# A change to a kernel

A Trainium2 kernel in raw Bass. Each change is traced through the code before it is run; then its result is given, and at the end why.

## The inputs

From the reference program:

~~~python
kernel_name = 'mk_metaformer_d1_conv_nchw128_r2_715e45'
~~~

The reference program's inputs, by name, type and shape:

~~~text
x: float32 [8, 64, 96, 96]
L0_conv_qkv_w: float32 [96, 32]
L0_conv_lepe_w: float32 [32, 1, 3, 3]
L0_conv_bias_table: float32 [49, 8]
L0_ffn_router_w: float32 [64, 8]
L0_ffn_router_b: float32 [8]
L0_ffn_expert_w: float32 [8, 64, 64]
L0_ffn_expert_b: float32 [8, 64]
~~~

## The kernel

This version passes the check below. Parts that the changes do not touch are left out, as marked.

~~~python
from contextlib import ExitStack
import numpy as np
import concourse.bass as bass
from concourse import mybir
FP32 = mybir.dt.float32
BF16 = mybir.dt.bfloat16
ALU = mybir.AluOpType
ACT = mybir.ActivationFunctionType
AX = mybir.AxisListType
B, C, H, W = 8, 64, 96, 96
CH = C // 2
HEADS, HD = 8, 4
SP = 4
TOK = SP * SP
E = 8
ROLL = 2
STRIPS = H // SP
SPX = SP * W
WIN = W // SP
UW = 8
UNITS = WIN // UW
PAIRED = WIN // 2
UPAIR = UW // 2
HALFW = W // 2
UPX = UW * TOK
KEYS = 4 * TOK
UK = UW * KEYS
TSLOT = 2 * UNITS
TBLK = SPX // 128
GE = 2 * E
N_UNIT, N_STRIP, N_TILE = B * STRIPS * UNITS, B * STRIPS, B * STRIPS // 2
IMT = STRIPS // 2
LN1_EPS, LN2_EPS = 1e-6, 1e-5
LAG = dict(
    centre=0, variance=1, store_xn=2, load_strips=9, value=11, query_key=12,
    spread_k=13, turn_v=14, place_bias=15, spread_v=17, score=16, shift=17,
    turn_p=19, product=20, divide=23,
    store_z=24, load_halo=29, load_tile=33, conv=34, y_first=37, y_second=38, y_third=38, tile_sum=39, tile_variance=40, router=41, logits=44,
    take_logits=44, gates=45, gap_exp=46, turn_gates=47, pair_yn=47, store_gates=48, spread_gates=49,
    expert_bias=52, products=53, experts=54, tile_out=56)
PERIOD = STRIPS * UNITS
DEPTH = LAG["tile_out"]
HEAD = -(-DEPTH // PERIOD) * PERIOD
PAIRS = E // 2
PRODUCT_AT = {(0, 1): 0, (1, 0): 1, (1, 1): 2, (2, 0): 3}
EXPERT_AT = {(0, 0): 0, (1, 0): 1, (1, 1): 2, (2, 0): 3}
SIDES = (0, -1, 1)
HALO = 2 * SP + 2
BOTH, ROLLED, PLAIN = 0, 1, 2
def conv_rows(t):
    rows = [[(0, 2 * SP, BOTH)], [(0, 2 * SP, BOTH)]]
    if t == 0:
        rows = [[(0, 1, ROLLED), (1, 2, BOTH), (2, 3, PLAIN), (3, 2 * SP, BOTH)],
                [(0, 1, BOTH), (1, 2, PLAIN), (2, 2 * SP, BOTH)]]
    if t == IMT - 1:
        rows[1] = [(0, 2 * SP - 1, BOTH), (2 * SP - 1, 2 * SP, ROLLED)]
    return rows
class Slot:
    def __init__(self, number, turn=None):
        self.n, self.turn = number, turn
    def _item(self, lag, span, total):
        at = self.n - LAG[lag]
        if self.turn is None and not 0 <= at // span < total:
            return None
        k = at // span
        return (k if self.turn is None else self.turn * (PERIOD // span) + k), k
    def unit(self, lag):
        return self._item(lag, 1, N_UNIT)
    def strip(self, lag):
        return self._item(lag, UNITS, N_STRIP) if (self.n - LAG[lag]) % UNITS == 0 else None
    def in_strip(self, lag):
        got = self._item(lag, UNITS, N_STRIP)
        return got and (*got, (self.n - LAG[lag]) % UNITS)
    def tile(self, lag):
        return self._item(lag, TSLOT, N_TILE) if (self.n - LAG[lag]) % TSLOT == 0 else None
    def in_tile(self, lag):
        got = self._item(lag, TSLOT, N_TILE)
        return got and (*got, (self.n - LAG[lag]) % TSLOT)
    def image(self, r, per_image):
        return r // per_image if self.turn is None else self.turn + r // per_image
    def later(self, residue, least):
        assert self.turn is None or residue >= least
        return residue >= least
def strips_to(s, count):
    return min(count, N_STRIP) if s.turn is None else count
def tiles_to(s, count):
    return min(count, N_TILE) if s.turn is None else count
def units_to(s, count):
    return min(count, N_UNIT) if s.turn is None else count
def pipeline(eng, body):
    turns = (N_UNIT - HEAD) // PERIOD - 1
    for n in range(HEAD):
        body(Slot(n))
    with eng.Fori(0, turns) as turn:
        for n in range(HEAD, HEAD + PERIOD):
            body(Slot(n, turn))
    for n in range(HEAD + turns * PERIOD, N_UNIT + DEPTH + 1):
        body(Slot(n))
def _constants():
# ... lines 100 to 103 left out
    parts = {
# ... lines 105 to 110 left out
        "rank": np.tile(E - np.arange(E), (128, 1)),
# ... lines 112 to 115 left out
def _place(parts):
    at, cols = {}, 0
    for name, a in parts.items():
        at[name] = (cols, a.shape[1])
        cols += a.shape[1]
    return at, cols
CONSTS = _constants()
TABLE_AT, TABLE_COLS = _place({**CONSTS, "wq": CONSTS["ident"], "wk": CONSTS["ident"], "wv": CONSTS["ident"],
# ... lines 124 to 128 left out
def tile_channels():
    return [half * CH + h * HEADS + a * 4 + m for m in range(4) for half in range(2) for h in range(HD) for a in range(2)]
def lay_tile(x):
    parts = x[:, tile_channels()].reshape(B, C, IMT, 2 * SP, 2, HALFW)
    return np.ascontiguousarray(parts.transpose(0, 2, 4, 1, 3, 5)).reshape(B, IMT, 128, SPX)
def unlay(out):
    parts = out.reshape(B, IMT, 2, C, 2 * SP, HALFW).transpose(0, 3, 1, 4, 2, 5).reshape(B, C, H, W)
    return np.ascontiguousarray(parts[:, np.argsort(tile_channels())])
def lay_tables(qkv_w, lepe_w, bias_table, router_w, router_b, expert_w, expert_b):
    t = np.zeros((128, TABLE_COLS), np.float32)
    def put(name, rows, col, value):
        at, n = TABLE_AT[name]
        t[:, at:at + n][rows, col] = value
# ... lines 142 to 160 left out
    for col, channel in enumerate(order):
        half, o = channel // CH, channel % CH
        for roll, name in ((0, "plain"), (ROLL, "rolled")):
# ... lines 164 to 168 left out
            for side in range(3):
                dw = SIDES[side] + 1
                put("taps_" + name, slice(0, C), side * C + col, taps[0, dw])
                put("taps_" + name, slice(C, 128), side * C + col, taps[1, dw])
                put("taps_" + name, slice(0, C), (3 + side) * C + col, taps[2, dw])
    for half in range(2):
        rows = slice(half * C, (half + 1) * C)
        put("router", rows, slice(half * E, (half + 1) * E), router_w[order])
        for p in range(E // 2):
            put("experts", rows, slice(p * C, (p + 1) * C), expert_w[2 * p + half][np.ix_(order, order)])
        for blk in range(TBLK):
            at = blk * GE + half * E
            put("expert_bias", slice(at, at + E), slice(blk * 128 + half * C, blk * 128 + (half + 1) * C),
                expert_b[:, order])
        put("router_bias", slice(half * E, (half + 1) * E), 0, router_b)
    return t
def metaformer_block(nc, x, x_tile, tables, out):
    ctx = ExitStack()
    with ctx:
        def sb(name, shape, dt=FP32):
            return ctx.enter_context(nc.sbuf_tensor(name, shape, dt))
        def sem(name):
            return ctx.enter_context(nc.semaphore(name))
        def sems(name):
            return [sem(name + "0"), sem(name + "1")]
        z = nc.dram_tensor("z", [B, 128, 2, H * HALFW], FP32, kind="Internal").ap()
        xn = nc.dram_tensor("xn", [B, C, H, W], FP32, kind="Internal").ap()
        gate_rows = nc.dram_tensor("gate_rows", [2, GE, SPX], FP32, kind="Internal").ap()
        table = sb("table", [128, TABLE_COLS])
        def const(name, rows=128):
            at, n = TABLE_AT[name]
            return table[0:rows, at:at + n]
        wq, wk, wv = const("wq"), const("wk"), const("wv")
        bias_tile = sb("bias_tile", [128, UPAIR, 2 * KEYS])
        xa = sb("xa", [128, 2, SPX])
        xs = sb("xs", [128, 4, SPX])
        halo = sb("halo", [128, 2, HALO * W])
        conv_w = sb("conv_w", [128, 3, 6, C])
        conv_parts = sb("conv_parts", [128, 2, 6, C])
        sq = sb("sq", [128, 2, SPX])
        rstd = sb("rstd", [128, 2, SPX])
        k_sb = sb("k_sb", [128, 2, SPX])
        v_sb = sb("v_sb", [128, 2, SPX])
        vt = sb("vt", [128, 2, PAIRED, HEADS, HD])
        qx = sb("qx", [128, 2, WIN, 2, TOK])
        kx = sb("kx", [128, 2, 4, SPX])
        vx = sb("vx", [128, 2, PAIRED, HEADS, 32])
        prob = sb("prob", [128, 4, UK])
        probT = sb("probT", [128, 2, PAIRED, 4, 32])
        row_max = sb("row_max", [128, 2, UW * 4])
        row_inv = sb("row_inv", [128, 2, SPX])
        fin = sb("fin", [128, 2, SPX])
        xt = sb("xt", [128, 2, SPX])
        z0t = sb("z0t", [128, 2, SPX])
        z2t = sb("z2t", [128, 2, SPX])
        y = sb("y", [128, 4, SPX])
# ... lines 225 to 233 left out
        yn_pair = sb("yn_pair", [128, 2, 2, SPX])
        gx = sb("gx", [128, 2, 2, SPX])
        y_out = sb("y_out", [128, 2, SPX])
        banks = [ctx.enter_context(nc.psum_tensor(f"bank{n}", [128, 512], FP32)) for n in range(8)]
        bank_s, bank_o, bank_d, bank_p, bank_c, bank_f = banks[0:2], banks[2], banks[3], banks[4:6], banks[6], banks[7]
        table_loaded = sem("table_loaded")
        x_loaded, xn_stored, xs_loaded = sems("x_loaded"), sems("xn_stored"), sems("xs_loaded")
        xc_made, xc_saved, sq_made, var_made = sem("xc_made"), sem("xc_saved"), sem("sq_made"), sem("var_made")
        ln_made, rstd_made, xn_made = sem("ln_made"), sem("rstd_made"), sem("xn_made")
        v_made = sem("v_made")
        conv_step, conv_w_made, halo_loaded, conv_made = sem("conv_step"), sem("conv_w_made"), sems("halo_loaded"), sem("conv_made")
        q_made, k_made, q_saved, k_saved = sem("q_made"), sem("k_made"), sem("q_saved"), sem("k_saved")
        v_copied, vt_made = sem("v_copied"), sem("vt_made")
        k_spread, v_spread, spread_cleared = sems("k_spread"), sem("v_spread"), sem("spread_cleared")
        banks_written, bias_made, bias_placed = sem("banks_written"), sem("bias_made"), sem("bias_placed")
        score_made, max_made, shifted = sem("score_made"), sem("max_made"), sem("shifted")
        exp_made, probT_made, pv_made = sem("exp_made"), sem("probT_made"), sem("pv_made")
        log_made, inv_made, fin_made = sem("log_made"), sem("inv_made"), sem("fin_made")
        z_stored, tile_loaded, out_stored = sems("z_stored"), sems("tile_loaded"), sems("out_stored")
        y_step, y_made = sem("y_step"), sem("y_made")
        fc_made, fc_saved, fsq_made, fvar_made = sem("fc_made"), sem("fc_saved"), sem("fsq_made"), sem("fvar_made")
        fln_made, frstd_made, yn_made = sem("fln_made"), sem("frstd_made"), sem("yn_made")
        logitT_made, logitT_saved, logit_made = sem("logitT_made"), sem("logitT_saved"), sem("logit_made")
        logit_saved, gap_made, gap_exp, gate_step = (
            sem("logit_saved"), sem("gap_made"), sem("gap_exp"), sem("gate_step"))
        yn_paired = sems("yn_paired")
        gates_made, gateT_made, gateT_saved = sem("gates_made"), sem("gateT_made"), sem("gateT_saved")
        gate_stored, gate_spread = sems("gate_stored"), [sem(f"gate_spread{p}") for p in range(PAIRS)]
        gx_made, expert_made, y_out_made = sem("gx_made"), sem("expert_made"), sem("y_out_made")
        passed = sem("passed")
        def wait_alone(eng, signal, count):
            eng.wait_ge(signal, count)
            eng.sem_inc(passed, 1)
        def windows(rows):
            return rows.rearrange("p (i n x) -> p n i x", i=SP, x=SP)
        def by_window(flat):
            return flat.rearrange("p (n i x) -> p n i x", i=SP, x=SP)
        def pair_columns(rows, at):
            return rows.rearrange("p (n m y j) -> p n y m j", m=4, y=2, j=TOK)[:, at // 2, at % 2]
        def out_window(rows, n):
            return rows.rearrange("p (i n x) -> p n i x", i=SP, x=SP)[:, n]
        def by_rows(flat, width):
            return flat.rearrange("p (i x) -> p i x", x=width)
        def tiles_loaded_to(s, r):
            last = r % IMT
            return s.image(r, IMT) * (30 + 2 * (r % 2)) + (last // 2 + 1) * 5 + (2 if last == IMT - 1 else 0)
        def halos_to(s, r):
            last = r % IMT
            return s.image(r, IMT) * 14 + (last // 2 + 1) * 2 + (2 if last >= IMT - 2 else 0)
        def per_row(flat):
            return flat.rearrange("p (r j) -> p r j", j=TOK)
        def over_keys(vec):
            return vec.unsqueeze(2).broadcast_to([128, UW * 4, TOK])
        MM = nc.tensor.matmul
        N_SPREAD_CLEARED = 2
        XS_DMAS, K_DMAS, V_PARTS, GATE_DMAS = 5, 8, 8, 2
        block = ctx.enter_context(nc.Block())
        @block.sync
        def _(sp):
            sp.dma_start(table[:, :], tables).then_inc(table_loaded, 16)
            x_flat = x.rearrange("b c r w -> b c (r w)")
            xn_flat = xn.rearrange("b c r w -> b c (r w)")
            def load_x(r, im):
                for half in range(2):
                    at = (r % IMT * (2 * SP) + half * SP) * W
                    sp.dma_start(xa[half * C:(half + 1) * C, r % 2, :],
                                 x_flat[bass.ds(im, 1)][:, :, at:at + SPX].rearrange("b c n -> c (b n)"))\
                        .then_inc(x_loaded[r % 2], 16)
            load_x(0, 0)
            def slot(s):
# ... lines 304 to 310 left out
                if ti := s.tile("store_xn"):
                    k, r = ti
                    wait_alone(sp, xn_made, k + 1)
                    im = bass.ds(s.image(r, IMT), 1)
                    for half in range(2):
                        at = (r % IMT * (2 * SP) + half * SP) * W
                        sp.dma_start(xn_flat[im][:, :, at:at + SPX].rearrange("b c n -> c (b n)"),
                                     xa[half * C:(half + 1) * C, r % 2, :]).then_inc(xn_stored[r % 2], 16)
                if ti := s.tile("load_strips"):
# ... lines 320 to 322 left out
                    if r % IMT < IMT - 1:
                        wait_alone(sp, xn_stored[(r + 1) % 2], ((k + 1) // 2 + 1) * 32)
                    if s.later(r, 2):
                        wait_alone(sp, k_made, (k - 1) * 2)
                    im, ring, t = bass.ds(s.image(r, IMT), 1), r % 2, r % IMT
                    def put(rows, at, src_c, row, n):
                        sp.dma_start(xs[rows, 2 * ring:2 * ring + 2, :].rearrange("p a n -> p (a n)")[:, at * W:(at + n) * W],
                                     xn_flat[im][:, src_c, row * W:(row + n) * W]
                                     .rearrange("b c n -> c (b n)")).then_inc(xs_loaded[ring], 16)
# ... lines 332 to 342 left out
                if ti := s.tile("load_halo"):
# ... lines 344 to 347 left out
                    def put_halo(copy, at, row, n):
                        sp.dma_start(halo[copy * C:(copy + 1) * C, r % 2, at * W:(at + n) * W],
                                     xn_flat[im][:, :, row * W:(row + n) * W].rearrange("b c n -> c (b n)"))\
                            .then_inc(halo_loaded[r % 2], 16)
# ... lines 352 to 364 left out
                if ti := s.tile("load_tile"):
# ... lines 366 to 380 left out
                    def put_z(dst, roll, y, at, row, rows):
                        sp.dma_start(dst[y * C:(y + 1) * C, r % 2, at * HALFW:(at + rows) * HALFW],
                                     z_of[roll, y][:, :, row * HALFW:(row + rows) * HALFW]).then_inc(tile_loaded[r % 2], 16)
                    for y_ in range(2):
                        put_z(z0t, 0, y_, 0, t * (2 * SP), 2 * SP)
                    for y_ in range(2):
                        if t == 0:
                            put_z(z2t, 1, y_, 0, H - ROLL, ROLL)
                            put_z(z2t, 1, y_, ROLL, 0, 2 * SP - ROLL)
                        else:
                            put_z(z2t, 1, y_, 0, t * (2 * SP) - ROLL, 2 * SP)
                if ti := s.tile("store_gates"):
                    k, r = ti
                    wait_alone(sp, gateT_saved, k + 1)
                    if s.later(r, 2):
                        for p in range(PAIRS):
                            wait_alone(sp, gate_spread[p], (k - 1) * (GATE_DMAS * 16))
                    sp.dma_start(gate_rows[r % 2].rearrange("g (b n) -> b g n", b=TBLK), gateT[:, r % 2, :]).then_inc(gate_stored[r % 2], 16)
                if (ti := s.in_tile("spread_gates")) and ti[2] < PAIRS:
                    k, r, p = ti
                    if p == 0:
                        wait_alone(sp, gate_stored[r % 2], (k // 2 + 1) * 16)
                    if s.later(r, 1):
                        wait_alone(sp, gx_made, (k - 1) * PAIRS + p + 1)
                    by_expert = gate_rows[r % 2].rearrange("(f p e) n -> e p f n", f=2, e=2)
# ... lines 406 to 409 left out
                if ti := s.tile("tile_out"):
                    k, r = ti
                    wait_alone(sp, y_out_made, k + 1)
                    t = (r + 1) % IMT
                    im = bass.ds(s.image(r, IMT), 1)
                    sp.dma_start(out[im][:, t].rearrange("b p n -> p (b n)"), y_out[:, r % 2, :])\
                        .then_inc(out_stored[r % 2], 16)
            pipeline(sp, slot)
            for p in range(2):
                sp.wait_ge(out_stored[p], N_TILE // 2 * 16)
        @block.gpsimd
        def _(pool):
            G = nc.gpsimd
            G.memset(kx[:, :, :, :].rearrange("p a c n -> p (a c n)"), 0.0).then_inc(spread_cleared, 1)
            G.memset(vx[:, :, :, :, :].rearrange("p a n k c -> p (a n k c)"), 0.0).then_inc(spread_cleared, 1)
            pool.wait_ge(spread_cleared, N_SPREAD_CLEARED)
            def slot(s):
                if st := s.strip("spread_k"):
                    k, r = st
                    wait_alone(pool, k_saved, k + 1)
                    if s.later(r, 2):
                        wait_alone(pool, score_made, (k - 1) * UNITS)
                    for m in range(4):
                        for at, to in ((0, C), (C, 0)):
                            pool.dma_start(kx[to + m:to + C:4, r % 2, m, :], k_sb[at + m:at + C:4, r % 2, :])\
                                .then_inc(k_spread[r % 2], 16)
                if ti := s.tile("pair_yn"):
                    k, r = ti
                    wait_alone(pool, yn_made, k + 1)
                    if s.later(r, 2):
                        wait_alone(pool, gx_made, (k - 1) * PAIRS)
                    for half in range(2):
                        for to in range(2):
                            pool.dma_start(yn_pair[to * C:(to + 1) * C, r % 2, half, :],
                                           yn[half * C:(half + 1) * C, r % 2, :]).then_inc(yn_paired[r % 2], 16)
            pipeline(pool, slot)
        @block.tensor
        def _(pe):
            pe.wait_ge(table_loaded, 16)
            pe.wait_ge(conv_w_made, 1)
            for p in range(2):
                MM(bank_s[p][:, :], const("ident"), table[:, 0:UK], start=True, stop=True).then_inc(banks_written, 1)
            def slot(s):
                ex = s.in_tile("experts")
                def expert(place):
                    p = ex and EXPERT_AT.get((ex[2], place))
                    if p is None:
                        return
                    k, r, _ = ex
                    pe.wait_ge(gx_made, k * PAIRS + (p + 1))
                    for half in range(2):
                        last = MM(bank_f[half * C:(half + 1) * C, 0:SPX], const("experts")[:, p * C:(p + 1) * C], gx[:, p % 2, half, :],
                                  start=False, stop=(p == PAIRS - 1), skip_group_check=True)
                    last.then_inc(expert_made, 1)
                if u := s.unit("score"):
                    n, r = u
                    k, kr, j = s.in_strip("score")
                    if j == 0:
                        pe.wait_ge(k_spread[kr % 2], (k // 2 + 1) * (K_DMAS * 16))
                        pe.wait_ge(q_saved, (k + 1) * 2)
                    wait_alone(pe, bias_placed, n + 1)
                    for w in range(UW):
                        win = j * UPAIR + w // 2 + w % 2 * PAIRED
                        for g in range(4):
                            at = slice(g * CH, g * CH + CH)
                            last = MM(pair_columns(bank_s[r % 2][at, :], w),
                                      qx[at, kr % 2, win, :, :].rearrange("p a i -> p (a i)"),
                                      kx[at, kr % 2, :, win * TOK:(win + 1) * TOK],
                                      start=False, stop=(w == UW - 1), skip_group_check=True)
                    last.then_inc(score_made, 1)
                if ti := s.tile("turn_gates"):
                    k, r = ti
                    wait_alone(pe, gates_made, k + 1)
                    nc.tensor.transpose(bank_p[1][0:TBLK * GE, 0:128], gate_tmp[:, 4, :], const("ident"))\
                        .then_inc(gateT_made, 1)
                expert(0)
                if ti := s.tile("variance"):
                    k, r = ti
                    pe.wait_ge(sq_made, k + 1)
                    if s.later(r, 2):
                        pe.wait_ge(k_saved, 2 * k - 3)
                    MM(bank_p[1][:, 0:SPX], const("mean"), sq[:, r % 2, :], start=True, stop=True).then_inc(var_made, 1)
                if st := s.strip("value"):
                    k, r = st
                    pe.wait_ge(xs_loaded[r // 2 % 2], (k // 4 + 1) * (XS_DMAS * 16))
                    if r % 2:
                        pe.wait_ge(sq_made, tiles_to(s, (k - 1) // 2 + 3))
                    if ti := s.tile("router"):
                        pe.wait_ge(fln_made, ti[0] + 1)
                    MM(bank_p[0][:, 0:SPX], wv, xs[:, r % 4, :], start=True, stop=True).then_inc(v_made, 1)
                if st := s.strip("query_key"):
                    k, r = st
                    if (s.n - LAG["router"] - 1) % TSLOT == 0 and (ti := Slot(s.n - 1, s.turn).tile("router")):
                        pe.wait_ge(logitT_saved, ti[0] + 1)
                    if (s.n - LAG["logits"] - 1) % TSLOT == 0 and (ti := Slot(s.n - 1, s.turn).tile("logits")):
                        pe.wait_ge(logit_saved, ti[0] + 1)
                    if r % 2:
                        pe.wait_ge(ln_made, tiles_to(s, (k - 1) // 2 + 3))
                    wait_alone(pe, v_copied, k + 1)
                    for g in range(4):
                        at, to = slice(g * CH, g * CH + CH), slice((g + 2) % 4 * CH, (g + 2) % 4 * CH + CH)
                        q_last = MM(bank_p[0][at, 0:SPX], wq[at, at], xs[at, r % 4, :], start=True, stop=True)
                        k_last = MM(bank_p[1][to, 0:SPX], wk[at, at], xs[at, r % 4, :], start=True, stop=True)
                    q_last.then_inc(q_made, 1)
                    k_last.then_inc(k_made, 1)
                expert(1)
                if ti := s.tile("logits"):
                    k, r = ti
                    pe.wait_ge(ln_made, tiles_to(s, k + (LAG["logits"] - LAG["variance"]) // TSLOT + 1))
                    wait_alone(pe, logitT_saved, k + 1)
                    for blk in range(TBLK):
                        last = nc.tensor.transpose(bank_p[1][:, blk * GE:(blk + 1) * GE],
                                                   logitT[:, blk * 128:(blk + 1) * 128], const("ident", GE)[:, 0:GE])
                    last.then_inc(logit_made, 1)
                if (ti := s.in_tile("conv")) and ti[2] < len(SIDES):
                    k, r, side = ti
                    t, dw = (r + 1) % IMT, SIDES[side]
                    if side == 0:
                        pe.wait_ge(halo_loaded[r % 2], halos_to(s, r) * 16)
                        if s.later(r, 1):
                            pe.wait_ge(y_step, k * 2 - 1)
                    first = [side == 0, side == 0]
                    for group, skip in ((0, 0), (1, 2)):
                        for top, end, which in conv_rows(t)[group]:
                            for y_ in range(2):
                                low, high = y_ * HALFW + max(0, -dw - y_), (y_ + 1) * HALFW - max(0, dw + y_ - 1)
                                last = MM(by_rows(bank_c[y_ * C:(y_ + 1) * C, 0:SPX], HALFW)
                                          [:, top:end, low - y_ * HALFW:high - y_ * HALFW],
                                          conv_w[:, which, group * 3 + side, :],
                                          by_rows(halo[:, r % 2, :], W)[:, top + skip:end + skip, low + dw:high + dw],
                                          start=first[y_], stop=(side == 2 and group == 1), skip_group_check=True)
                                first[y_] = False
                    if side == 2:
                        last.then_inc(conv_made, 1)
                if u := s.unit("product"):
# ... lines 545 to 547 left out
                    if j == 0:
                        pe.wait_ge(v_spread, (k + 1) * V_PARTS)
                        if s.later(kr, 1):
                            pe.wait_ge(fin_made, k)
# ... lines 552 to 559 left out
                    if j == UNITS - 1:
                        for a in range(2):
                            cols = slice(a * (SPX // 2), (a + 1) * (SPX // 2))
                            for m in range(4):
                                last = MM(bank_d[32 * m:32 * m + 32, cols]
                                          .rearrange("p (i n x) -> p i n x", i=SP, x=SP), const("ones"),
                                          probT[:, kr % 2, :, m, a * TOK:(a + 1) * TOK]
                                          .rearrange("p n (i x) -> p i n x", x=SP), start=True, stop=True)
                    last.then_inc(pv_made, 1)
                if ti := s.tile("centre"):
                    k, r = ti
                    pe.wait_ge(x_loaded[r % 2], (k // 2 + 1) * 32)
                    if s.later(r, 2):
                        pe.wait_ge(q_saved, (2 * k - 3) * 2)
                    MM(bank_p[0][:, 0:SPX], const("centre"), xa[:, r % 2, :], start=True, stop=True).then_inc(xc_made, 1)
                if ti := s.tile("tile_sum"):
                    k, r = ti
                    pe.wait_ge(y_made, k + 1)
                    pe.wait_ge(k_saved, strips_to(s, 2 * k + 10))
                    MM(bank_p[1][:, 0:SPX], const("centre"), y[:, r % 4, :], start=True, stop=True).then_inc(fc_made, 1)
                if ti := s.tile("tile_variance"):
                    k, r = ti
                    pe.wait_ge(fsq_made, k + 1)
                    pe.wait_ge(q_saved, strips_to(s, 2 * k + 10) * 2)
                    MM(bank_p[0][:, 0:SPX], const("mean"), ysq[:, :], start=True, stop=True).then_inc(fvar_made, 1)
                if ti := s.tile("router"):
                    k, r = ti
# ... lines 587 to 591 left out
                if ti := s.tile("expert_bias"):
# ... lines 593 to 601 left out
        def _(act):
            S = nc.scalar
            S.preload_act_table_set("natural_log_exp_and_others")
            act.wait_ge(table_loaded, 16)
            act.wait_ge(banks_written, 2)
            S.activation(bias_tile[:, :, :], const("bias").unsqueeze(1).broadcast_to([128, UPAIR, 2 * KEYS]),
                         ACT.Copy).then_inc(bias_made, 1)
            act.wait_ge(bias_made, 1)
            act.wait_ge(spread_cleared, N_SPREAD_CLEARED)
            def slot(s):
                if ti := s.tile("gap_exp"):
                    act.wait_ge(gap_made, ti[0] + 1)
                    S.activation(gate_vec[:, 2, :], gate_vec[:, 2, :], ACT.Exp).then_inc(gap_exp, 1)
                if st := s.strip("divide"):
                    k, r = st
                    act.wait_ge(pv_made, (k + 1) * UNITS)
                    if s.later(r, 2):
                        act.wait_ge(fin_made, k - 1)
                    S.activation(row_inv[:, r % 2, :], bank_d[:, 0:SPX], ACT.Ln).then_inc(log_made, 1)
                    act.wait_ge(log_made, k + 1)
                    S.activation(row_inv[:, r % 2, :], row_inv[:, r % 2, :], ACT.Exp, scale=-1.0).then_inc(inv_made, 1)
                if ti := s.tile("turn_gates"):
                    k, r = ti
                    act.wait_ge(gateT_made, k + 1)
                    if s.later(r, 2):
                        act.wait_ge(expert_made, (k - 1) * PAIRS)
                    S.activation(gateT[:, r % 2, :], bank_p[1][0:TBLK * GE, 0:128], ACT.Copy).then_inc(gateT_saved, 1)
                if ti := s.tile("variance"):
                    k, r = ti
                    act.wait_ge(var_made, k + 1)
                    S.activation(rstd[:, r % 2, :], bank_p[1][:, 0:SPX], ACT.Ln, bias=const("eps1")).then_inc(ln_made, 1)
                    act.wait_ge(ln_made, k + 1)
                    S.activation(rstd[:, r % 2, :], rstd[:, r % 2, :], ACT.Exp, scale=-0.5).then_inc(rstd_made, 1)
                if st := s.strip("value"):
                    k, r = st
                    act.wait_ge(v_made, k + 1)
                    if s.later(r, 2):
                        act.wait_ge(vt_made, k - 1)
                    S.activation(by_window(v_sb[:, r % 2, :]), windows(bank_p[0][:, 0:SPX]), ACT.Copy).then_inc(v_copied, 1)
                if u := s.unit("shift"):
                    n, r = u
                    act.wait_ge(shifted, n + 1)
                    S.activation(prob[:, r % 4, :], prob[:, r % 4, :], ACT.Exp).then_inc(exp_made, 1)
                if st := s.in_strip("spread_v"):
                    k, r, j = st
                    if j == 0:
                        act.wait_ge(vt_made, k + 1)
                        if s.later(r, 2):
                            act.wait_ge(pv_made, (k - 1) * UNITS)
                    for part in range(3 * j, min(3 * j + 3, V_PARTS)):
                        g, y_ = part // 2, part % 2
                        at, col = slice(g * CH, g * CH + CH), y_ * TOK + g * HD
                        S.activation(vx[at, r % 2, :, :, col:col + HD].rearrange("p n k h -> p (n k) h"),
                                     vt[at, r % 2, :, :, :].rearrange("p n k h -> p (n k) h"), ACT.Copy,
                                     scale=const("mask_v")[at, y_:y_ + 1]).then_inc(v_spread, 1)
                if u := s.unit("place_bias"):
                    n, r = u
                    if s.later(r, 2):
                        act.wait_ge(shifted, n - 1)
                    S.activation(bank_s[r % 2][:, :], bias_tile[:, :, :].rearrange("p n k -> p (n k)"),
                                 ACT.Copy).then_inc(bias_placed, 1)
                if st := s.strip("query_key"):
                    k, r = st
                    if s.later(r, 2):
                        act.wait_ge(score_made, (k - 1) * UNITS)
                    act.wait_ge(q_made, k + 1)
                    for a in range(2):
                        S.activation(qx[:, r % 2, :, a, :].rearrange("p n (r w) -> p n r w", w=SP),
                                     windows(bank_p[0][:, 0:SPX]), ACT.Copy,
                                     scale=const("mask_q")[:, a:a + 1]).then_inc(q_saved, 1)
                if st := s.strip("query_key"):
                    k, r = st
                    act.wait_ge(k_made, k + 1)
                    if s.later(r, 2):
                        act.wait_ge(k_spread[r % 2], k // 2 * (K_DMAS * 16))
                    S.activation(by_window(k_sb[:, r % 2, :]), windows(bank_p[1][:, 0:SPX]),
                                 ACT.Copy).then_inc(k_saved, 1)
                if ti := s.tile("centre"):
                    k, r = ti
                    act.wait_ge(xc_made, k + 1)
                    S.activation(xa[:, r % 2, :], bank_p[0][:, 0:SPX], ACT.Copy).then_inc(xc_saved, 1)
                    S.activation(sq[:, r % 2, :], bank_p[0][:, 0:SPX], ACT.Square).then_inc(sq_made, 1)
                if ti := s.tile("tile_sum"):
                    k, r = ti
                    act.wait_ge(fc_made, k + 1)
                    if s.later(r, 2):
                        act.wait_ge(yn_paired[r % 2], k // 2 * 64)
                    S.activation(yn[:, r % 2, :], bank_p[1][:, 0:SPX], ACT.Copy).then_inc(fc_saved, 1)
                    S.activation(ysq[:, :], bank_p[1][:, 0:SPX], ACT.Square).then_inc(fsq_made, 1)
                if ti := s.tile("tile_variance"):
                    k, r = ti
                    act.wait_ge(fvar_made, k + 1)
                    S.activation(yrstd[:, :], bank_p[0][:, 0:SPX], ACT.Ln, bias=const("eps2")).then_inc(fln_made, 1)
                    act.wait_ge(fln_made, k + 1)
                    S.activation(yrstd[:, :], yrstd[:, :], ACT.Exp, scale=-0.5).then_inc(frstd_made, 1)
                if ti := s.tile("router"):
                    k, r = ti
                    act.wait_ge(logitT_made, k + 1)
                    S.activation(logitT[:, :], bank_p[1][0:GE, 0:SPX], ACT.Identity,
                                 bias=const("router_bias", GE)).then_inc(logitT_saved, 1)
            pipeline(act, slot)
        @block.vector
        def _(dve):
            V = nc.vector
            dve.wait_ge(table_loaded, 16)
            for which, name in ((0, "plain"), (1, "rolled")):
                V.tensor_tensor(conv_parts[:, which, :, :], const("taps_" + name).rearrange("p (t c) -> p t c", c=C),
                                const("v_" + name).unsqueeze(1).broadcast_to([128, 6, C]), ALU.mult)\
                    .then_inc(conv_step, 1)
            dve.wait_ge(conv_step, 2)
            for which in (BOTH, ROLLED, PLAIN):
                V.tensor_tensor(conv_w[:, which, :, :], conv_parts[:, 0, :, :], conv_parts[:, 1, :, :],
                                ALU.add).then_inc(conv_step, 1)
            dve.wait_ge(conv_step, 5)
            V.tensor_copy(conv_w[0:C, ROLLED, :, :], conv_parts[0:C, 1, :, :]).then_inc(conv_step, 1)
            dve.wait_ge(conv_step, 6)
            V.tensor_copy(conv_w[0:C, PLAIN, :, :], conv_parts[0:C, 0, :, :]).then_inc(conv_w_made, 1)
            GT = TBLK * 2
            def per_e(v):
                return v.rearrange("p (t e) -> p t e", e=E)
            def wide(vec):
                return vec.unsqueeze(2).broadcast_to([128, GT, E])
            rank = const("rank").unsqueeze(1).broadcast_to([128, GT, E])
            one1, one2, tmp, rest2, gates = (gate_tmp[:, k, :] for k in range(5))
            best1, best2, gap, vec, total, inv = (gate_vec[:, k, :] for k in range(6))
            GATE_SPLIT, GATE_STEPS = 12, 17
            def gate_step_of(s, k, r, at):
# ... lines 729 to 732 left out
                else:
                    dve.wait_ge(gate_step, k * (GATE_STEPS - 2) + (at if at < GATE_SPLIT else at - 1))
                if at == 14 and s.later(r, 1):
                    dve.wait_ge(gateT_made, k)
                best, src, hot = (best1, logits[:, :], one1) if at < 6 else (best2, rest2, one2)
# ... lines 738 to 763 left out
            def slot(s):
                working = s.in_tile("gates")
                def gate_work(*steps):
                    if working and working[2] < 2:
                        for at in range(*steps[working[2]]):
                            gate_step_of(s, working[0], working[1], at)
                ex = s.in_tile("products")
                def gate_product(place):
                    p = ex and PRODUCT_AT.get((ex[2], place))
                    if p is None:
                        return
                    k, r, _ = ex
                    dve.wait_ge(gate_spread[p], (k + 1) * (GATE_DMAS * 16))
                    if p == 0:
                        dve.wait_ge(yn_paired[r % 2], (k // 2 + 1) * 64)
                    if r * PAIRS + p >= 2:
                        dve.wait_ge(expert_made, k * PAIRS + p - 1)
                    V.tensor_tensor(gx[:, p % 2, :, :], gate_wide[:, p, :, :], yn_pair[:, r % 2, :, :], ALU.mult)\
                        .then_inc(gx_made, 1)
                shift = s.unit("shift")
                if shift:
                    n, r = shift
                    dve.wait_ge(score_made, n + 1)
                    V.tensor_reduce(row_max[:, r % 2, :], per_row(bank_s[r % 2][:, :]), AX.X, ALU.max).then_inc(max_made, 1)
                gate_work((0, 1), (0, 0))
                if shift:
                    n, r = shift
                    dve.wait_ge(max_made, n + 1)
                    V.tensor_tensor(per_row(prob[:, r % 4, :]), per_row(bank_s[r % 2][:, :]),
# ... lines 793 to 795 left out
                if yt := s.tile("tile_out"):
                    k, r = yt
                    dve.wait_ge(expert_made, (k + 1) * PAIRS)
                    if s.later(r, 2):
                        dve.wait_ge(out_stored[r % 2], k // 2 * 16)
                    V.tensor_tensor(y_out[:, r % 2, :], bank_f[:, 0:SPX], y[:, r % 4, :], ALU.add).then_inc(y_out_made, 1)
                if st := s.strip("divide"):
                    k, r = st
                    dve.wait_ge(inv_made, k + 1)
                    if s.later(r, 2):
                        dve.wait_ge(z_stored[r % 2], k // 2 * 16)
                    V.tensor_tensor(fin[:, r % 2, :], bank_o[:, 0:SPX], row_inv[:, r % 2, :], ALU.mult).then_inc(fin_made, 1)
                gate_work((2, 3), (13, 14))
                if st := s.strip("turn_v"):
                    k, r = st
                    dve.wait_ge(v_copied, k + 1)
                    if s.later(r, 2):
                        dve.wait_ge(v_spread, (k - 1) * V_PARTS)
                    V.transpose(vt[:, r % 2, :, :, :].rearrange("p n k h -> p (n k h)"),
                                v_sb[:, r % 2, :].rearrange("p (y n j) -> p n y j", y=2, j=TOK)).then_inc(vt_made, 1)
                if yt := s.tile("y_first"):
                    k, r = yt
                    dve.wait_ge(tile_loaded[r % 2], tiles_loaded_to(s, r) * 16)
                    if s.later(r, 4):
                        dve.wait_ge(y_out_made, k - 3)
                    dve.wait_ge(conv_made, k + 1)
                    V.tensor_tensor(y[:, r % 4, :], bank_c[:, 0:SPX], xt[:, r % 2, :], ALU.add).then_inc(y_step, 1)
                if yt := s.tile("router"):
                    k, r = yt
                    dve.wait_ge(frstd_made, k + 1)
                    V.tensor_tensor(yn[:, r % 2, :], yn[:, r % 2, :], yrstd[:, :], ALU.mult).then_inc(yn_made, 1)
                if ti := s.tile("take_logits"):
                    k, r = ti
                    dve.wait_ge(logit_made, k + 1)
                    V.tensor_copy(logits[:, :], bank_p[1][:, 0:TBLK * GE]).then_inc(logit_saved, 1)
                gate_work((3, 4), (14, 15))
                if yt := s.tile("y_second"):
# ... lines 833 to 837 left out
                if yt := s.tile("y_third"):
# ... lines 839 to 842 left out
                if u := s.unit("turn_p"):
                    n, r = u
                    k, kr, j = s.in_strip("turn_p")
                    dve.wait_ge(exp_made, n + 1)
                    if j == 0 and s.later(kr, 2):
                        dve.wait_ge(pv_made, (k - 1) * UNITS)
                    V.transpose(probT[:, kr % 2, j * UPAIR:(j + 1) * UPAIR, :, :].rearrange("p n m i -> p (n m i)"),
                                prob[:, r % 4, :]).then_inc(probT_made, 1)
                gate_work((8, 10), (0, 0))
                if ti := s.tile("variance"):
# ... lines 853 to 857 left out
def kernel(**inputs):
# ... lines 859 to 871 left out
    args = [nc.dram_tensor(name, a.shape, _mybir.dt.from_np(a.dtype), kind="ExternalInput").ap()
            for name, a in arrays.items()]
    args.append(nc.dram_tensor("out_y", (B, IMT, 128, SPX), _mybir.dt.float32, kind="ExternalOutput").ap())
# ... lines 875 to 878 left out
~~~

## The check

Each version is built for the chip and then run in the instruction-level simulator with its race detector on. The run must end, and the outputs must be finite and agree with the reference within bounds. A version can fail by a data race, a semaphore race, a deadlock, NaN or inf, wrong values, a read of memory that it has not written, or a refusal by the build. The simulator fills memory that was never written with NaN and refuses most reads of bytes that still belong to an earlier tile.

## Change 1, to the kernel above

~~~diff
--- before.py
+++ after.py
@@ -208,8 +208,7 @@
         sq = sb("sq", [128, 2, SPX])
         rstd = sb("rstd", [128, 2, SPX])
         k_sb = sb("k_sb", [128, 2, SPX])
-        v_sb = sb("v_sb", [128, 2, SPX])
-        vt = sb("vt", [128, 2, PAIRED, HEADS, HD])
+        v_sb = sb("v_sb", [128, 2, 3, PAIRED, TOK])
         qx = sb("qx", [128, 2, WIN, 2, TOK])
         kx = sb("kx", [128, 2, 4, SPX])
         vx = sb("vx", [128, 2, PAIRED, HEADS, 32])
@@ -243,7 +242,7 @@
         v_made = sem("v_made")
         conv_step, conv_w_made, halo_loaded, conv_made = sem("conv_step"), sem("conv_w_made"), sems("halo_loaded"), sem("conv_made")
         q_made, k_made, q_saved, k_saved = sem("q_made"), sem("k_made"), sem("q_saved"), sem("k_saved")
-        v_copied, vt_made = sem("v_copied"), sem("vt_made")
+        v_copied = sem("v_copied")
         k_spread, v_spread, spread_cleared = sems("k_spread"), sem("v_spread"), sem("spread_cleared")
         banks_written, bias_made, bias_placed = sem("banks_written"), sem("bias_made"), sem("bias_placed")
         score_made, max_made, shifted = sem("score_made"), sem("max_made"), sem("shifted")
@@ -280,13 +279,17 @@
         def halos_to(s, r):
             last = r % IMT
             return s.image(r, IMT) * 14 + (last // 2 + 1) * 2 + (2 if last >= IMT - 2 else 0)
+        def padded(three):
+            flat = three.rearrange("p z n j -> p (z n j)")
+            own, other = flat[:, 0:SPX], flat[:, SPX // 2:SPX // 2 + SPX]
+            return bass.AP(own.tensor, own.offset, [own.ap[0], [TOK, WIN], [SPX // 2, 2], [1, TOK]])
         def per_row(flat):
             return flat.rearrange("p (r j) -> p r j", j=TOK)
         def over_keys(vec):
             return vec.unsqueeze(2).broadcast_to([128, UW * 4, TOK])
         MM = nc.tensor.matmul
-        N_SPREAD_CLEARED = 2
-        XS_DMAS, K_DMAS, V_PARTS, GATE_DMAS = 5, 8, 8, 2
+        N_SPREAD_CLEARED = 3
+        XS_DMAS, K_DMAS, V_PARTS, GATE_DMAS = 5, 8, 4, 2
         block = ctx.enter_context(nc.Block())
         @block.sync
         def _(sp):
@@ -422,6 +425,7 @@
             G = nc.gpsimd
             G.memset(kx[:, :, :, :].rearrange("p a c n -> p (a c n)"), 0.0).then_inc(spread_cleared, 1)
             G.memset(vx[:, :, :, :, :].rearrange("p a n k c -> p (a n k c)"), 0.0).then_inc(spread_cleared, 1)
+            G.memset(v_sb[:, :, :, :, :].rearrange("p a z n j -> p (a z n j)"), 0.0).then_inc(spread_cleared, 1)
             pool.wait_ge(spread_cleared, N_SPREAD_CLEARED)
             def slot(s):
                 if st := s.strip("spread_k"):
@@ -505,7 +509,7 @@
                         pe.wait_ge(logit_saved, ti[0] + 1)
                     if r % 2:
                         pe.wait_ge(ln_made, tiles_to(s, (k - 1) // 2 + 3))
-                    wait_alone(pe, v_copied, k + 1)
+                    wait_alone(pe, v_copied, (k + 1) * 2)
                     for g in range(4):
                         at, to = slice(g * CH, g * CH + CH), slice((g + 2) % 4 * CH, (g + 2) % 4 * CH + CH)
                         q_last = MM(bank_p[0][at, 0:SPX], wq[at, at], xs[at, r % 4, :], start=True, stop=True)
@@ -636,24 +640,15 @@
                     k, r = st
                     act.wait_ge(v_made, k + 1)
                     if s.later(r, 2):
-                        act.wait_ge(vt_made, k - 1)
-                    S.activation(by_window(v_sb[:, r % 2, :]), windows(bank_p[0][:, 0:SPX]), ACT.Copy).then_inc(v_copied, 1)
+                        act.wait_ge(v_spread, (k - 1) * V_PARTS)
+                    for y_ in range(2):
+                        S.activation(v_sb[:, r % 2, 2 * y_, :, :].rearrange("p n (i x) -> p n i x", x=SP),
+                                     windows(bank_p[0][:, 0:SPX])[:, y_ * PAIRED:(y_ + 1) * PAIRED], ACT.Copy)\
+                            .then_inc(v_copied, 1)
                 if u := s.unit("shift"):
                     n, r = u
                     act.wait_ge(shifted, n + 1)
                     S.activation(prob[:, r % 4, :], prob[:, r % 4, :], ACT.Exp).then_inc(exp_made, 1)
-                if st := s.in_strip("spread_v"):
-                    k, r, j = st
-                    if j == 0:
-                        act.wait_ge(vt_made, k + 1)
-                        if s.later(r, 2):
-                            act.wait_ge(pv_made, (k - 1) * UNITS)
-                    for part in range(3 * j, min(3 * j + 3, V_PARTS)):
-                        g, y_ = part // 2, part % 2
-                        at, col = slice(g * CH, g * CH + CH), y_ * TOK + g * HD
-                        S.activation(vx[at, r % 2, :, :, col:col + HD].rearrange("p n k h -> p (n k) h"),
-                                     vt[at, r % 2, :, :, :].rearrange("p n k h -> p (n k) h"), ACT.Copy,
-                                     scale=const("mask_v")[at, y_:y_ + 1]).then_inc(v_spread, 1)
                 if u := s.unit("place_bias"):
                     n, r = u
                     if s.later(r, 2):
@@ -704,6 +699,7 @@
         def _(dve):
             V = nc.vector
             dve.wait_ge(table_loaded, 16)
+            dve.wait_ge(spread_cleared, N_SPREAD_CLEARED)
             for which, name in ((0, "plain"), (1, "rolled")):
                 V.tensor_tensor(conv_parts[:, which, :, :], const("taps_" + name).rearrange("p (t c) -> p t c", c=C),
                                 const("v_" + name).unsqueeze(1).broadcast_to([128, 6, C]), ALU.mult)\
@@ -806,13 +802,16 @@
                         dve.wait_ge(z_stored[r % 2], k // 2 * 16)
                     V.tensor_tensor(fin[:, r % 2, :], bank_o[:, 0:SPX], row_inv[:, r % 2, :], ALU.mult).then_inc(fin_made, 1)
                 gate_work((2, 3), (13, 14))
-                if st := s.strip("turn_v"):
-                    k, r = st
-                    dve.wait_ge(v_copied, k + 1)
-                    if s.later(r, 2):
-                        dve.wait_ge(v_spread, (k - 1) * V_PARTS)
-                    V.transpose(vt[:, r % 2, :, :, :].rearrange("p n k h -> p (n k h)"),
-                                v_sb[:, r % 2, :].rearrange("p (y n j) -> p n y j", y=2, j=TOK)).then_inc(vt_made, 1)
+                if st := s.in_strip("turn_v"):
+                    k, r, j = st
+                    if j == 0:
+                        dve.wait_ge(v_copied, (k + 1) * 2)
+                        if s.later(r, 2):
+                            dve.wait_ge(pv_made, (k - 1) * UNITS)
+                    for g in range(2 * j, min(2 * j + 2, V_PARTS)):
+                        at = slice(g * CH, g * CH + CH)
+                        V.transpose(vx[at, r % 2, :, :, :].rearrange("p n k (y m) -> p y (n k) m", y=2)
+                                    [:, :, :, g * HD:(g + 1) * HD], padded(v_sb[at, r % 2, :, :, :])).then_inc(v_spread, 1)
                 if yt := s.tile("y_first"):
                     k, r = yt
                     dve.wait_ge(tile_loaded[r % 2], tiles_loaded_to(s, r) * 16)
~~~

### Trace

1. Hunks in order.
- `v_sb` becomes [128, 2, 3, PAIRED, TOK]; `vt` goes.
- Semaphore `vt_made` goes.
- New helper `padded` builds a hand-made view of one `v_sb` slot. `N_SPREAD_CLEARED` goes 2→3, `V_PARTS` 8→4.
- GpSimd adds a memset of `v_sb`, incrementing `spread_cleared`.
- TensorE `query_key` waits `v_copied` at `(k + 1) * 2`.
- ScalarE `value` waits `v_spread` in place of `vt_made` and makes two copies from `bank_p[0]`; the `spread_v` block goes.
- VectorE waits `spread_cleared` at its start.
- VectorE `turn_v` becomes per-slot, waits `v_copied`, `pv_made`, and transposes `padded(v_sb)` straight into `vx`, incrementing `v_spread`.
- Partly left out: `_constants`, `gate_step_of`, `kernel`, `lay_tables`, `slot`.

2. Numbers: SPX = 384, WIN = 24, UW = 8, UNITS = 3, PAIRED = 12, TOK = 16, PERIOD = 72, HEAD = 72. One `v_sb` slot holds 3·192 = 576 floats. Growth is 2·192·4 = 1,536 bytes per partition, and dropping `vt` (2·12·8·4·4 = 3,072 bytes) more than returns it. Space shrinks.

3. Does `padded` read the right bytes? Element (n, y, j) sits at 16n + 192y + j. For n = 0, y = 0 reads block z=0 window 0 and y = 1 reads z=1, which only the memset writes, so zeros. For n = 11 the pair is z=0 window 11 and z=1 window 11. For n = 12, y = 0 reads z=1 window 0 (zeros) and y = 1 reads z=2 window 0. The largest address is 16·23 + 192 + 15 = 575, inside 576. Dim 0 is `own.ap[0]`, so partitions come from dim 0 alone, as the Trainium skill's SBUF page requires.

4. Does the output match? `vx[at, r % 2]` is viewed as (y, (n k), m) and cut to 4 columns: 2·96·4 = 768 elements, equal to 24·32. Blocks 0..11 land in y = 0, column g·4, and blocks 12..23 in y = 1, column 16 + g·4. The removed code used `col = y_ * TOK + g * HD`, the same columns, with zeros where the row's half differs from `y_`; that `mask_v` is this 0/1 mask is left out. The two ScalarE copies put windows 0..11 in z=0 and 12..23 in z=2, agreeing with the earlier `(y n j)` order. The layout holds.

5. Are the clears ordered before use? ScalarE and VectorE both wait `spread_cleared` at `N_SPREAD_CLEARED` = 3, and exactly three memsets increment it. `vx` now has VectorE as writer, and the new `dve.wait_ge(spread_cleared, N_SPREAD_CLEARED)` covers that. GpSimd's start depends only on its own memsets, so nothing circles there.

6. Counts. `turn_v` runs g = 0, 1 at j = 0, g = 2, 3 at j = 1, and nothing at j = 2: four increments, equal to `V_PARTS`. Product's `(k + 1) * V_PARTS` is therefore met exactly by strip k. `v_copied` rises by 2 per strip; both readers use `(k + 1) * 2`, so `bank_p[0]` is drained before q is written there.

7. Is `v_sb` reused safely? ScalarE `value` for strip k is at slot 3k + 11 and waits `v_spread` at 4(k − 1), completed by VectorE for strip k − 2 at slot 3(k − 2) + 15 = 3k + 9. That is an earlier slot, so the wait is satisfiable provided VectorE gets that far.

8. The removed block carried `act.wait_ge(pv_made, (k - 1) * UNITS)` at `spread_v`, lag 17, protecting `vx[r % 2]` from the products of strip k − 2. The new block carries `dve.wait_ge(pv_made, (k - 1) * UNITS)` at `turn_v`, lag 14. As data protection it is right: the last reader is unit 2 of strip k − 2. Can it be met at that point?

9. The last product of strip k − 2 is unit 3(k − 2) + 2 = 3k − 4, at TensorE slot 3k − 4 + 20 = 3k + 16. Formerly ScalarE asked at slot 3k + 17, after it. Now VectorE asks at slot 3k + 14, before it. This hangs only if TensorE needs later VectorE work to reach that product.

10. First trips. For k = 0 and 1, `s.later(r, 2)` is false, so no wait. For k = 2, j = 0, VectorE is at slot 20 and waits `pv_made` ≥ 3. Units 0, 1, 2 have products at TensorE slots 20, 21, 22. Within slot 20 VectorE has already issued `shift` for unit 3, but `turn_p` (lag 19) for unit 1 stands after `turn_v` in the same body, and `turn_p` for unit 2 is at slot 21.

11. Product multiplies by `probT`, written only by VectorE's `turn_p`. The exact product wait is in lines left out, so a chain through printed lines is worth tracing too. TensorE's slot 22 issues `score` for unit 6 ahead of `product` for unit 2. That score has `wait_alone(pe, bias_placed, n + 1)`, i.e. 7. Bias 7 is ScalarE's `place_bias` for unit 6 at slot 21, which has `act.wait_ge(shifted, n - 1)`, i.e. 5. `shifted` counts VectorE's `shift` units, as `act.wait_ge(shifted, n + 1)` shows; the fifth is unit 4, at VectorE slot 4 + 17 = 21.

12. So VectorE at slot 20 waits for `pv_made` = 3; that needs TensorE slot 22; its score needs ScalarE slot 21; that needs VectorE slot 21. VectorE's queue is strict FIFO (Trainium skill, PSUM page), and slot 21 lies behind the blocked wait. The cycle closes. At most two products can complete through this chain; if product waits for `probT` of its unit, only one.

13. Could another increment raise `pv_made`? The printed one is a single `last.then_inc(pv_made, 1)` per product unit, as the divide wait `(k + 1) * UNITS` also implies. Nothing about timing helps: the cycle is in program order, on every schedule.

14. Remaining places: the transpose's 4-wide output runs and the hand-built view as builder operands; the Trainium skill states no rule on a 32×32 transpose's output run width, and the view stays in bounds (step 3). No race or wrong value was found in what precedes slot 20.

15. Weighed: layouts, counts and clears agree, but the moved `pv_made` wait sits three slots too early for the engine that also makes `shift` and `turn_p`. The forecast is a deadlock at strip 2, certain on every schedule, with a builder refusal of the transpose operands the lesser possibility.

Verdict before the run: it deadlocks (chance of passing: 3 in 100).

### Result

The version deadlocked.

~~~text
DeadlockException: Deadlock detected!
simulate(): machine quiescent with 54 timeline(s) still parked — deadlock:
  core 0 I-107: parked on SemWait { wait: SyncWait { sync_type: semaphore, id: 140, ant_name: Some("fin_made"), wait_mode: sem_ge_imm, wait_value: Some(1), wait_reg: None }, receive_overhead_ns: 0 }
  core 0 I-24560: parked on SemWait { wait: SyncWait { sync_type: semaphore, id: 134, ant_name: Some("shifted"), wait_mode: sem_ge_imm, wait_value: Some(5), wait_reg: None }, receive_overhead_ns: 8 }
  core 0 I-27853: parked on SemWait { wait: SyncWait { sync_type: semaphore, id: 137, ant_name: Some("pv_made"), wait_mode: sem_ge_imm, wait_value: Some(3), wait_reg: None }, receive_overhead_ns: 7 }
[cut]
~~~

## Trying a fix

Steps 9 to 12 found this fault: VectorE is parked on `pv_made` 3 and ScalarE on `shifted` 5; the printed message is cut. The repair keeps the wait but delays `turn_v` to lag 16, after `turn_p` of unit 3k - 4; 17 would delay `v_sb`'s release further.

~~~diff
--- before.py
+++ after.py
@@ -34,5 +34,5 @@
 LAG = dict(
     centre=0, variance=1, store_xn=2, load_strips=9, value=11, query_key=12,
-    spread_k=13, turn_v=14, place_bias=15, spread_v=17, score=16, shift=17,
+    spread_k=13, turn_v=16, place_bias=15, spread_v=17, score=16, shift=17,
     turn_p=19, product=20, divide=23,
     store_z=24, load_halo=29, load_tile=33, conv=34, y_first=37, y_second=38, y_third=38, tile_sum=39, tile_variance=40, router=41, logits=44,
~~~

VectorE asks at slot 3k + 16, with `shift` and `turn_p` of slot 3k + 15 issued, so TensorE can finish unit 3k - 4. The four transposes end at slot 3k + 17, before the product at 3k + 20. The tightest new edge is ScalarE's `value` at 3k + 11, which needs VectorE's `turn_v` of that same slot; no printed wait closes a cycle. Transpose values after strip 1 and left-out waits remain the risk, a smaller one. Chance of passing: 86 in 100.

The patched version passed the check.

The run confirms that the build accepts the patch and that no wait stays unmet in the simulator; it was not run on a chip. The patch cures the fault and keeps the whole change. It gives up slack: ScalarE's `value` waits on transposes of slot 3k + 11, no longer 3k + 9. The `pv_made` wait, needing TensorE's product of its own slot 3k + 16, is as tight as the edge called "tightest". `spread_v=17` has no printed reader left.

## Why change 1 failed

The deciding rule is in the code: each engine meets its waits in program order, so a wait must not stand ahead of work of the same engine that its increment needs. Before the change, ScalarE asked in slot 3k + 17, after the product in slot 3k + 16, while VectorE's `shift` and `turn_p` ran on. The Trainium skill's page on debugging hangs names unsatisfiable semaphore waits as a cause, so a chip would hang too (not run).

The trace in hindsight. The forecast was right. Steps 9 to 12 decided it and hold: slot 3k + 14 against 3k + 16, then the cycle for k = 2. Step 15 calls the wait three slots too early; three is how far it moved, from 3k + 17 to 3k + 14, and the patch passes with it two slots later than in the change. Step 11 passes over an earlier ScalarE wait for the same 5, the Exp of unit 4 in slot 21, which stands before `place_bias`. Steps 4 and 11 touched left-out lines (`mask_v`, the product's `probT` wait) and said so; the cycle needs neither. The patched version keeps the `padded` view and the narrow transpose output and passes, which settles step 14's operand doubt for this check only.

To carry over. When a wait moves to another engine in a software pipeline, compare its slot with the slot of the increment it needs, and check whether that increment depends on work the new engine issues behind the wait.
